# Attention pipeline rework: softmax scale moved to the exponential, two-slot rope buffer, three-slot attention-output ring, reordered Pool and PE periods

A Trainium2 kernel in raw Bass, reviewed for correctness before it was run.

## The reference

~~~python
import numpy as np
import jax
import jax.numpy as jnp
def _softmax(x, axis=-1):
    return jax.nn.softmax(x, axis=axis)
def _gelu(x):
    return jax.nn.gelu(x, approximate=True)
def _silu(x):
    return jax.nn.silu(x)
def _sigmoid(x):
    return jax.nn.sigmoid(x)
def _layernorm(x, axis=-1, eps=1e-05):
    m = jnp.mean(x, axis=axis, keepdims=True)
    v = jnp.var(x, axis=axis, keepdims=True)
    return (x - m) / jnp.sqrt(v + eps)
def _scatter_add(tgt, idx, src, axis=0):
    return tgt.at[idx].add(src)
def _segment_sum(src, seg, n):
    return jax.ops.segment_sum(src, seg, n)
kernel_name = 'mk_macaron_d1_jaxref_r8_55cd96'
def setup_inputs(seed: int=0):
    np.random.seed(seed)
    _w = jnp.asarray
    def _L0_attn_setup():
        import jax, jax.numpy as jnp
        import numpy as np
        DIM = 128
        HEADS = 16
        DIM_HEAD = 64
        NUM_FREQS = 16
        INNER = HEADS * DIM_HEAD
        def rotate_half(x):
            x1 = x[..., ::2]
            x2 = x[..., 1::2]
            return jnp.concatenate((-x2, x1), axis=-1)
        def rope_fourier_cache(seq_len, head_dim, num_freqs):
            freqs = 10000.0 ** (-jnp.arange(0, head_dim, 2, dtype=jnp.float32) / head_dim)
            pos = jnp.arange(seq_len, dtype=jnp.float32)[:, None]
            angles = pos * freqs
            sin = jnp.sin(angles)
            cos = jnp.cos(angles)
            sin = jnp.stack([sin, sin], axis=-1).reshape(seq_len, head_dim)
            cos = jnp.stack([cos, cos], axis=-1).reshape(seq_len, head_dim)
            ffreqs = jnp.arange(1, num_freqs + 1, dtype=jnp.float32)
            p = jnp.arange(seq_len, dtype=jnp.float32)[:, None]
            fourier = jnp.concatenate([jnp.sin(p * ffreqs), jnp.cos(p * ffreqs)], axis=-1)
            return (sin, cos, fourier)
        key = jax.random.key(seed)
        ks = jax.random.split(key, 6)
        b, n = (4, 256)
        x = jax.random.normal(ks[0], (b, n, DIM), dtype=jnp.float32)
        w_qkv = jax.random.normal(ks[1], (3 * INNER, DIM), dtype=jnp.float32) * DIM ** (-0.5)
        w_fproj = jax.random.normal(ks[2], (DIM_HEAD, 2 * NUM_FREQS), dtype=jnp.float32) * (2 * NUM_FREQS) ** (-0.5)
        b_fproj = jax.random.normal(ks[3], (DIM_HEAD,), dtype=jnp.float32) * 0.02
        w_out = jax.random.normal(ks[4], (DIM, INNER), dtype=jnp.float32) * INNER ** (-0.5)
        b_out = jax.random.normal(ks[5], (DIM,), dtype=jnp.float32) * 0.02
        return {'x': x, 'w_qkv': w_qkv, 'w_fproj': w_fproj, 'b_fproj': b_fproj, 'w_out': w_out, 'b_out': b_out}
    _L0_attn_in = _L0_attn_setup()
    def _L0_ffn_setup():
        import math
        import jax, jax.numpy as jnp
        import numpy as np
        B, S, H = (4, 256, 128)
        E, K, I = (8, 2, 128)
        NSH = 2
        CF, RSF = (1.25, 1.0)
        key = jax.random.key(seed)
        ks = jax.random.split(key, 8)
        w = lambda k, sh: jax.random.normal(k, sh, dtype=jnp.float32) * 0.02
        return {'hidden_states': jax.random.normal(ks[0], (B, S, H), dtype=jnp.float32), 'gate_w': w(ks[1], (E, H)), 'we_gate': w(ks[2], (E, I, H)), 'we_up': w(ks[3], (E, I, H)), 'we_down': w(ks[4], (E, H, I)), 'ws_gate': w(ks[5], (NSH * I, H)), 'ws_up': w(ks[6], (NSH * I, H)), 'ws_down': w(ks[7], (H, NSH * I))}
    _L0_ffn_in = _L0_ffn_setup()
    _d = {'L0_attn_x': _L0_attn_in['x'], 'L0_attn_w_qkv': _L0_attn_in['w_qkv'], 'L0_attn_w_fproj': _L0_attn_in['w_fproj'], 'L0_attn_b_fproj': _L0_attn_in['b_fproj'], 'L0_attn_w_out': _L0_attn_in['w_out'], 'L0_attn_b_out': _L0_attn_in['b_out'], 'L0_ffn_gate_w': _L0_ffn_in['gate_w'], 'L0_ffn_we_gate': _L0_ffn_in['we_gate'], 'L0_ffn_we_up': _L0_ffn_in['we_up'], 'L0_ffn_we_down': _L0_ffn_in['we_down'], 'L0_ffn_ws_gate': _L0_ffn_in['ws_gate'], 'L0_ffn_ws_up': _L0_ffn_in['ws_up'], 'L0_ffn_ws_down': _L0_ffn_in['ws_down']}
    _x0 = _d['L0_attn_x']
    _d['L0_attn_x'] = jax.random.normal(jax.random.fold_in(jax.random.key(seed), 1), (8, 512, 128), dtype=_x0.dtype)
    del _x0
    return _d
def reference(L0_attn_x, L0_attn_w_qkv, L0_attn_w_fproj, L0_attn_b_fproj, L0_attn_w_out, L0_attn_b_out, L0_ffn_gate_w, L0_ffn_we_gate, L0_ffn_we_up, L0_ffn_we_down, L0_ffn_ws_gate, L0_ffn_ws_up, L0_ffn_ws_down):
    def _L0_attn_ref(x, w_qkv, w_fproj, b_fproj, w_out, b_out):
        import jax, jax.numpy as jnp
        import numpy as np
        DIM = 128
        HEADS = 16
        DIM_HEAD = 64
        NUM_FREQS = 16
        INNER = HEADS * DIM_HEAD
        def rotate_half(x):
            x1 = x[..., ::2]
            x2 = x[..., 1::2]
            return jnp.concatenate((-x2, x1), axis=-1)
        def rope_fourier_cache(seq_len, head_dim, num_freqs):
            freqs = 10000.0 ** (-jnp.arange(0, head_dim, 2, dtype=jnp.float32) / head_dim)
            pos = jnp.arange(seq_len, dtype=jnp.float32)[:, None]
            angles = pos * freqs
            sin = jnp.sin(angles)
            cos = jnp.cos(angles)
            sin = jnp.stack([sin, sin], axis=-1).reshape(seq_len, head_dim)
            cos = jnp.stack([cos, cos], axis=-1).reshape(seq_len, head_dim)
            ffreqs = jnp.arange(1, num_freqs + 1, dtype=jnp.float32)
            p = jnp.arange(seq_len, dtype=jnp.float32)[:, None]
            fourier = jnp.concatenate([jnp.sin(p * ffreqs), jnp.cos(p * ffreqs)], axis=-1)
            return (sin, cos, fourier)
        b, n, _ = x.shape
        scale = DIM_HEAD ** (-0.5)
        qkv = x @ w_qkv.T
        q, k, v = jnp.split(qkv, 3, axis=-1)
        def to_heads(t):
            return t.reshape(b, n, HEADS, DIM_HEAD).transpose(0, 2, 1, 3)
        q, k, v = (to_heads(q), to_heads(k), to_heads(v))
        sin, cos, fourier = rope_fourier_cache(n, DIM_HEAD, NUM_FREQS)
        fenc = fourier @ w_fproj.T + b_fproj
        fenc = fenc[None, None]
        q = q * cos + rotate_half(q) * sin + fenc
        k = k * cos + rotate_half(k) * sin + fenc
        dots = jnp.einsum('bhid,bhjd->bhij', q, k) * scale
        attn = jax.nn.softmax(dots, axis=-1)
        out = jnp.einsum('bhij,bhjd->bhid', attn, v)
        out = out.transpose(0, 2, 1, 3).reshape(b, n, INNER)
        return out @ w_out.T + b_out
    def _L0_ffn_ref(hidden_states, gate_w, we_gate, we_up, we_down, ws_gate, ws_up, ws_down):
        import math
        import jax, jax.numpy as jnp
        import numpy as np
        B, S, H = (4, 256, 128)
        E, K, I = (8, 2, 128)
        NSH = 2
        CF, RSF = (1.25, 1.0)
        orig_shape = hidden_states.shape
        x = hidden_states.reshape(-1, H)
        N = x.shape[0]
        logits = x.astype(jnp.float32) @ gate_w.astype(jnp.float32).T
        scores = jax.nn.softmax(logits, axis=-1)
        topk_w, topk_idx = jax.lax.top_k(scores, K)
        topk_w = topk_w / (topk_w.sum(-1, keepdims=True) + 1e-20) * RSF
        capacity = math.ceil(CF * N * K / E)
        flat = topk_idx.reshape(-1)
        one_hot = jax.nn.one_hot(flat, E, dtype=jnp.int32)
        pos = jnp.cumsum(one_hot, axis=0) - 1
        pos_tok = jnp.take_along_axis(pos, flat[:, None], axis=1)[:, 0]
        keep = (pos_tok < capacity).reshape(N, K)
        topk_w = topk_w * keep.astype(topk_w.dtype)
        comb = jnp.zeros((N, E), jnp.float32).at[jnp.arange(N)[:, None], topk_idx].add(topk_w)
        g = jnp.einsum('nh,eih->nei', x, we_gate)
        u = jnp.einsum('nh,eih->nei', x, we_up)
        eo = jnp.einsum('nei,ehi->neh', jax.nn.silu(g) * u, we_down)
        y = jnp.einsum('neh,ne->nh', eo, comb)
        sh = jax.nn.silu(x @ ws_gate.T) * (x @ ws_up.T) @ ws_down.T
        return (y + sh).reshape(orig_shape)
    x = L0_attn_x
    x = x + 0.5 * _L0_ffn_ref(_layernorm(x, axis=-1), L0_ffn_gate_w, L0_ffn_we_gate, L0_ffn_we_up, L0_ffn_we_down, L0_ffn_ws_gate, L0_ffn_ws_up, L0_ffn_ws_down)
    x = x + _L0_attn_ref(_layernorm(x, axis=-1), L0_attn_w_qkv, L0_attn_w_fproj, L0_attn_b_fproj, L0_attn_w_out, L0_attn_b_out)
    x = x + 0.5 * _L0_ffn_ref(_layernorm(x, axis=-1), L0_ffn_gate_w, L0_ffn_we_gate, L0_ffn_we_up, L0_ffn_we_down, L0_ffn_ws_gate, L0_ffn_ws_up, L0_ffn_ws_down)
    return x
_drawn_inputs = setup_inputs
def setup_inputs(seed=0):
    import zlib
    import numpy as np
    out = dict(_drawn_inputs(seed))
    spreads = {}
    factors = {'L0_attn_b_fproj': 8.0,
     'L0_ffn_gate_w': 8.0,
     'L0_ffn_we_gate': 8.0,
     'L0_ffn_we_up': 8.0,
     'L0_ffn_we_down': 8.0,
     'L0_ffn_ws_gate': 7.103,
     'L0_ffn_ws_up': 7.023,
     'L0_ffn_ws_down': 7.053,
     'L0_attn_b_out': 2.684}
    for name, (base, spread) in spreads.items():
        noise = np.random.default_rng([zlib.crc32(name.encode()), seed]).standard_normal(out[name].shape)
        drawn = base * np.exp(spread * noise) if base else spread * noise
        out[name] = jnp.asarray(drawn.astype(out[name].dtype))
    for name, factor in factors.items():
        out[name] = (out[name] * factor).astype(out[name].dtype)
    return out
~~~

## The kernel before

This version passed the check below.

Parts that the change does not touch are left out, as marked.

~~~python
from contextlib import ExitStack
import concourse.bass as bass
from concourse import mybir
F32 = mybir.dt.float32
F32R = mybir.dt.float32r
BF16 = mybir.dt.bfloat16
I32 = mybir.dt.int32
ALU = mybir.AluOpType
ACT = mybir.ActivationFunctionType
AX = mybir.AxisListType
P = 128
B, T, D = 8, 512, 128
TT = T // P
HEADS, DH = 16, 64
INNER = HEADS * DH
PAIRS = HEADS // 2
NF = 32
E, NSH, TOPK = 8, 2, 2
GROUPS = NSH + E
CAPACITY = -(-5 * B * T * TOPK // (4 * E))
EPS = 1e-5
QSCALE = DH ** -0.5
QK = 2
NH = 5
SETS = 3
SPLIT3 = 3
RSQRT_MAGIC = 0x5F3759DF
NEWTON = 3
ROUTE_STEPS = 21
LN_STAGES = 7 + 3 * NEWTON
LN_STEPS = TT + 7 + 2 + 4 * NEWTON + TT - 1
# ... lines 32 to 42 left out
def macaron(nc, x, w_gate_up, w_down, gate_t, w_qk, w_v, w_out, b_out, fproj, bproj,
            rope, fourier, consts, consts_b, sel, rows, out):
    with ExitStack() as ctx:
        def sb(name, shape, dt=F32):
            return ctx.enter_context(nc.sbuf_tensor(name, shape, dt))
        def sem(name):
            return ctx.enter_context(nc.semaphore(name))
# ... lines 50 to 55 left out
        gate_hi = sb("gate_hi", [P, E], F32R)
        gate_lo = sb("gate_lo", [P, E], F32R)
        qk_hi = sb("qk_hi", [P, PAIRS, QK, P], F32R)
        qk_lo = sb("qk_lo", [P, PAIRS, QK, P], F32R)
        v_hi = sb("v_hi", [P, INNER], F32R)
        v_lo = sb("v_lo", [P, INNER], F32R)
        wo = sb("wo", [P, PAIRS, D])
        bo = sb("bo", [P, D])
        rope_t = sb("rope_t", [P, 2, T])
        fenc = sb("fenc", [P, 2, T])
        ident = sb("ident", [P, P])
        ident_b = sb("ident_b", [P, P], BF16)
        before_b = sb("before_b", [P, P], BF16)
        ones_b = sb("ones_b", [P, P], BF16)
        lower = sb("lower", [P, E, E])
        sel_b = sb("sel_b", [P, E, P], BF16)
        x2_hi = sb("x2_hi", [P, 2, T], F32R)
        x2_lo = sb("x2_lo", [P, 2, T], F32R)
        xn = sb("xn", [P, TT, D])
# ... lines 75 to 78 left out
        rs = sb("rs", [P, TT])
        rsi = sb("rsi", [P, TT], I32)
        nt = sb("nt", [P, 3, TT])
        work = sb("work", [P, 3 * 4096])
        v_all = work[:, 0:4096].rearrange("p (t n) -> p t n", t=TT)
        pt = work[:, 4096:].rearrange("p (g k n) -> p g k n", g=2, k=TT)
        st_qk = work[:, 0:PAIRS * QK * P].rearrange("p (a b n) -> p a b n", a=PAIRS, b=QK)
        st_v = work[:, 4096:4096 + INNER]
        st_gu = work[:, 4096 + INNER:4096 + INNER + 2 * GROUPS * P]
        o_t = sb("o_t", [P, 4, T])
        act_g, prod = o_t[:, 0:2, :], o_t[:, 2:4, :]
        comb_t = sb("comb_t", [P, T], BF16)
        route = sb("route", [P, 8, TT, E])
        rec_all = sb("rec_all", [P, 2, T])
        pairs = rec_all[:, 0].rearrange("p (n m) -> p n m", n=2)
        pair_gt, pair_ge = (pairs[:, n].rearrange("p (t a e) -> p t a e", t=TT, a=E) for n in range(2))
        small = sb("small", [P, 8, TT])
        mask_b = sb("mask_b", [P, TT, E], BF16)
        count_b = sb("count_b", [P, E], BF16)
        count = sb("count", [P, E])
        tile_n = sb("tile_n", [P, E])
        comb3 = sb("comb3", [P, TT, SPLIT3, E], BF16)
        qk_h = sb("qk_h", [P, SETS, QK, T], F32R)
        qk_l = sb("qk_l", [P, SETS, QK, T], F32R)
        hid_hi, hid_lo = qk_h[:, SETS - 1], qk_l[:, SETS - 1]
        turn = sb("turn", [P, QK, T])
        side = sb("side", [P, QK, T])
        side_turned = sb("side_turned", [P, QK, T])
        neg_max = sb("neg_max", [P, 2, P])
        own_rows = sb("own_rows", [P, TT])
        shift = sb("shift", [P, 2, T], F32R)
        ones_r = sb("ones_r", [P, P], F32R)
        ones_f = sb("ones_f", [P, 32])
        o_raw = sb("o_raw", [P, 2, T])
        den_rows = sb("den_rows", [P, T])
        den_c = sb("den_c", [P, 2, 2, TT])
        den_sum = sb("den_sum", [P, 2, TT])
        rec_c = sb("rec_c", [P, 2, 2, TT])
        den_d = nc.dram_tensor("den_d", (B * PAIRS, 4, T), F32).ap()
        rec_d = nc.dram_tensor("rec_d", (B * PAIRS, 2, T), F32).ap()
        st_down = work[:, 4096 + INNER + 2 * GROUPS * P:4096 + INNER + 3 * GROUPS * P]
        free = 4096 + INNER + 3 * GROUPS * P
        fourier_s, fproj_s = work[0:NF, free:free + T], work[0:NF, free + T:free + T + P]
        bproj_s = sb("bproj_s", [P, 1])
        banks = ctx.enter_context(nc.psum_tensor("banks", [P, 8, T], F32))
        bank = [banks[:, i, :] for i in range(8)]
# ... lines 125 to 132 left out
        def setup_sync(sp):
# ... lines 134 to 138 left out
            sp.dma_start(fproj_s, fproj).then_inc(in_fourier, 16)
            sp.dma_start(bproj_s[:], bproj).then_inc(in_fourier, 16)
            sp.dma_start(lower[:].rearrange("p a b -> p (a b)"), consts[1][:, 0:E * E]).then_inc(in_small, 16)
            sp.dma_start(st_down, w_down).then_inc(in_ffn, 16)
# ... lines 143 to 145 left out
            for b in range(1, B):
                sp.dma_start(x_tok[:, b], x[b].rearrange("(t p) d -> p t d", p=P)).then_inc(in_x, 16)
            sp.dma_start(work[:, 0:PAIRS * QK * P], w_qk).then_inc(in_att, 16)
            sp.dma_start(st_v, w_v).then_inc(in_att, 16)
            sp.dma_start(wo[:].rearrange("p g d -> p (g d)"), w_out).then_inc(in_att, 16)
            sp.dma_start(rope_t[:].rearrange("p a t -> p (a t)"), rope).then_inc(in_att, 16)
            sp.dma_start(bo[:], b_out).then_inc(in_att, 16)
            sp.dma_start(own_rows[:], rows).then_inc(in_att, 16)
        def setup_act(act):
            act.wait_ge(in_first, 32)
            nc.scalar.activation(gate_hi[:], gate_w[:], ACT.Copy).then_inc(w_hi_ready, 1)
            act.wait_ge(in_fourier, 48)
            act.wait_ge(fenc_ps, 1)
            nc.scalar.activation(fenc[:, 1, :], bank[6][:], ACT.Identity, bias=bproj_s[:, 0:1]).then_inc(fenc_ready, 1)
            act.wait_ge(fenc_ready, 1)
            nc.scalar.activation(fenc[:, 0, :], fenc[:, 1, :], ACT.Copy, scale=QSCALE).then_inc(fenc_ready, 1)
        def ffn_weights_high(act):
            act.wait_ge(in_ffn, 32)
            nc.scalar.activation(gu_hi[:].rearrange("p g n -> p (g n)"), st_gu, ACT.Copy).then_inc(w_hi_ready, 1)
            nc.scalar.activation(down_hi[:].rearrange("p g n -> p (g n)"), st_down, ACT.Copy).then_inc(w_hi_ready, 1)
        def setup_dve(dve):
            nc.vector.memset(ones_b[:], 1.0).then_inc(consts_ready, 1)
            nc.vector.memset(comb_t[:], 0.0).then_inc(consts_ready, 1)
            nc.vector.memset(neg_max[:], 0.0).then_inc(consts_ready, 1)
            nc.vector.memset(ones_f[:], 1.0).then_inc(consts_ready, 1)
            nc.vector.memset(ones_r[:].bitcast(F32), 1.0).then_inc(consts_ready, 1)
        def gate_low(dve):
            dve.wait_ge(w_hi_ready, 1)
            nc.vector.tensor_tensor(gate_lo[:], gate_w[:], gate_hi[:], ALU.subtract).then_inc(w_lo_ready, 1)
        def gate_up_low(dve):
            dve.wait_ge(w_hi_ready, 2)
            nc.vector.tensor_tensor(gu_lo[:].rearrange("p g n -> p (g n)"), st_gu,
                                    gu_hi[:].rearrange("p g n -> p (g n)"), ALU.subtract).then_inc(w_lo_ready, 1)
        def down_low(dve):
            dve.wait_ge(w_hi_ready, 3)
            nc.vector.tensor_tensor(down_lo[:].rearrange("p g n -> p (g n)"), st_down,
                                    down_hi[:].rearrange("p g n -> p (g n)"), ALU.subtract).then_inc(w_lo_ready, 1)
        def setup_pe(pe):
            pe.wait_ge(in_fourier, 48)
            nc.tensor.matmul(bank[6][:], fproj_s, fourier_s, start=True, stop=True).then_inc(fenc_ps, 1)
        def norm_stage(steps, n, xb):
            even, odd = stats[:, :, 0:3], stats[:, :, 3:6]
# ... lines 188 to 225 left out
        def ffn(tag, last, follow=None):
# ... lines 227 to 231 left out
            G, U, C = (bank[0], bank[1]), (bank[2], bank[3]), (bank[4], bank[5])
            Y, M = bank[6], bank[7]
            YT = C[1]
# ... lines 235 to 239 left out
            LAG_Y = 4
            OPEN = 4
            NORM_EARLY_AT = {5: range(0, 1), 6: range(1, 4), 7: range(4, 7), 8: range(7, 9), 9: range(9, 11)}
            NORM_AT = {0: range(11, 13), 1: range(13, 15), 2: range(15, 16)}
            NORM_FIRST_AT = {0: range(0, 4), 1: range(4, 10), 2: range(10, 16)}
            ROUTE_EARLY_AT = {6: range(0, 2), 7: range(2, 5), 8: range(5, 6), 9: range(6, 8)}
            ROUTE_AT = {0: range(8, 14), 1: range(14, 20)}
            FRONT_AT, GATE_AT, LOGITS_AT, EXP_AT, POSITIONS_AT, COMBINE_AT = 4, 6, 6, 7, 2, 3
# ... lines 248 to 268 left out
            def pe(pe):
# ... lines 270 to 285 left out
                def gate_up(b, k, before, more):
                    if k == 0:
                        pe.wait_ge(s["x_lo_ready"], b + 1)
                    for dst, j, read, done in ((G[k % 2], 0, "silu", "gate_ps"),
# ... lines 290 to 294 left out
                        for n, (w, a) in enumerate(((gu_hi, x2_hi), (gu_lo, x2_hi), (gu_hi, x2_lo))):
                            ins = nc.tensor.matmul(dst[:], w[:, j + k, :], of_batch(a, b),
                                                   start=(n == 0), stop=(n == 2))
                        ins.then_inc(s[done], 1)
                def positions(b):
                    pe.wait_ge(s["masks"], b + 1)
# ... lines 301 to 325 left out
                def project(b, k, before):
# ... lines 327 to 329 left out
                    for n, (w, a) in enumerate(((down_hi, hid_hi), (down_lo, hid_hi), (down_hi, hid_lo))):
                        ins = nc.tensor.matmul(Y[:], w[:, k, :], a[:, k % 2, :], start=(k == 0 and n == 0),
                                               stop=(k == GROUPS - 1 and n == 2))
                    ins.then_inc(s["y_ps"], 1)
                def transpose_y(b):
                    pe.wait_ge(s["y_copied"], b)
# ... lines 336 to 350 left out
                def step(b, k, before, more):
                    gate_up(b, k, before, more)
                    if k == LAG_Y - 1 and not before:
                        pe.wait_ge(w_lo_ready, 3)
                    if k == COMBINE_AT:
                        combine_t(b)
# ... lines 357 to 373 left out
                front(0)
                pe.wait_ge(w_lo_ready, 1)
                gate(0)
                turn_logits(0)
                pe.wait_ge(in_small, 16 * 4)
                pe.wait_ge(consts_ready, 5)
                pe.wait_ge(w_lo_ready, 2)
                pe.wait_ge(fenc_ready, 1)
                groups(pe, step, end)
            def act(act):
                def x_high(b):
                    act.wait_ge(s["xt_ps"], b + 1)
                    nc.scalar.activation(xh(b), M[:], ACT.Copy).then_inc(s["x_hi_ready"], 1)
                def copy_logits(b):
                    act.wait_ge(s["logits_t"], b + 1)
                    nc.scalar.activation(log_t, M[:], ACT.Copy).then_inc(s["logits_copied"], 1)
                def exponentials(b):
                    act.wait_ge(s["shifted"], b + 1)
                    nc.scalar.activation(route[:, 1], route[:, 0], ACT.Exp).then_inc(s["exps"], 1)
                def silu(b, k, before):
                    act.wait_ge(s["gate_ps"], group(b, k + 1))
                    if before or k >= 2:
                        act.wait_ge(s["gated"], group(b, k - 1))
                    nc.scalar.activation(act_g[:, k % 2, :], G[k % 2][:], ACT.Silu).then_inc(s["silu"], 1)
                def hidden_high(b, k, before):
                    if k < NSH:
# ... lines 400 to 402 left out
                    if before or k >= 2:
                        act.wait_ge(s["y_ps"], group(b, k - 1))
                    nc.scalar.activation(hid_hi[:, k % 2, :], hid[:, k % NH, :], ACT.Copy)\
                      .then_inc(s["hid_hi_ready"], 1)
                def copy_y(b):
                    act.wait_ge(s["y_ps"], b * GROUPS)
                    nc.scalar.activation(y_f, Y[:], ACT.Copy, scale=0.5).then_inc(s["y_copied"], 1)
                def step(b, k, before, more):
                    silu(b, k, before)
# ... lines 412 to 437 left out
            def dve(dve):
# ... lines 439 to 442 left out
                def x_low(b):
                    dve.wait_ge(s["x_hi_ready"], b + 1)
                    nc.vector.tensor_tensor(xl(b), M[:], xh(b),
                                            ALU.subtract).then_inc(s["x_lo_ready"], 1)
                def route_stage(n, b):
                    tt, ts = nc.vector.tensor_tensor, nc.vector.tensor_scalar
# ... lines 449 to 452 left out
                    elif n == 1:
                        tt(big(0), logits, per_e(small_t(0)), ALU.subtract).then_inc(s["shifted"], 1)
                    elif n == 2:
                        dve.wait_ge(s["exps"], b + 1)
# ... lines 457 to 500 left out
                    else:
                        tt(comb3[:, :, 2, :], big(7), comb3[:, :, 1, :], ALU.subtract).then_inc(s["comb_parts"], 1)
                def combine_ready(b, before):
                    dve.wait_ge(s["comb_ps"], b + 1)
# ... lines 505 to 507 left out
                def gated(b, k, before):
# ... lines 509 to 518 left out
                    nc.vector.tensor_tensor(dst, act_g[:, k % 2, :], U[k % 2][:],
                                            ALU.mult).then_inc(s["gated"], 1)
                def weighted(b, k):
                    dve.wait_ge(s["weight_ps"], b * E + (k - NSH + 1))
# ... lines 523 to 525 left out
                    nc.vector.tensor_tensor(hid[:, k % NH, :], prod[:, k % 2, :], C[k % 2][:],
                                            ALU.mult).then_inc(s["hidden"], 1)
                def residual(b):
                    dve.wait_ge(s["yt_ps"], b)
# ... lines 530 to 579 left out
                dve.wait_ge(in_small, 16 * 4)
                dve.wait_ge(w_lo_ready, 2)
                for k in (7, 8, 9):
                    norm_and_route((), 1, ROUTE_EARLY_AT[k], 0)
# ... lines 584 to 596 left out
                end(B)
            def pool(pool):
                def hidden_low(b, k, before):
                    pool.wait_ge(s["hid_hi_ready"], group(b, k + 1))
                    if before or k >= 2:
                        pool.wait_ge(s["y_ps"], group(b, k - 1))
                    nc.gpsimd.tensor_tensor(hid_lo[:, k % 2, :], hid[:, k % NH, :], hid_hi[:, k % 2, :],
                                            ALU.subtract).then_inc(s["hid_lo_ready"], 1)
                after_attention(pool)
                for k in range(2):
# ... lines 607 to 623 left out
        def attention():
# ... lines 625 to 631 left out
            S = [banks[:, 2 * i:2 * i + 2, :] for i in range(2)]
            M2 = banks[:, 4:6, :]
            O, J = bank[6], bank[7]
            OWN = (slice(0, DH), slice(DH, P))
            Q, K = 0, 1
            N = B * PAIRS
            YS = N // 2
            W_ALL = 3 + PAIRS + 2
            FILL_AT = 5
            EARLY_FRONT, EARLY_K, EARLY_Q = 5, 7, 8
            PERIODS = range(-3, N + 4)
            NORM_U = (3, 5, 6, 7)
            def at_least(eng, sem_, n):
                if n > 0:
                    eng.wait_ge(sem_, n)
            def exists(g):
                return 0 <= g < N
            def value_tile(p):
                n = p + 3
                return (n // (2 * TT), n // TT % 2, n % TT) if 0 <= n < B * 2 * TT else None
            def ys_before(p):
                return min(max((p - 3) // 2, 0), YS)
            def y_at(p):
                return (p - 4) // 2 if p % 2 == 0 and 0 <= p - 4 < N else None
            def front_at(p):
                return (p + 4) // PAIRS if (p + 4) % PAIRS == 0 and 1 <= (p + 4) // PAIRS < B else None
            def qk_high(act, b):
                act.wait_ge(in_att, 16 * 6)
                pair = bass.ds(b, 1)
                nc.scalar.activation(qk_hi[:, pair, K], st_qk[:, pair, K], ACT.Copy)
                nc.scalar.activation(qk_hi[:, pair, Q], st_qk[:, pair, Q], ACT.Copy,
                                     scale=QSCALE).then_inc(w_hi_ready, 1)
            def qk_low(dve, b):
                dve.wait_ge(w_hi_ready, b + 4)
                pair = bass.ds(b, 1)
                nc.vector.tensor_tensor(qk_lo[:, pair, K], st_qk[:, pair, K], qk_hi[:, pair, K], ALU.subtract)
                nc.vector.scalar_tensor_tensor(qk_lo[:, pair, Q], st_qk[:, pair, Q], QSCALE,
                                               qk_hi[:, pair, Q], ALU.mult, ALU.subtract).then_inc(w_lo_ready, 1)
            def early_pe(pe, k):
                if k == EARLY_FRONT:
                    pe.wait_ge(ffn1["xn_ready"], B + 1)
                    front(0)
                if k == EARLY_K:
                    pe.wait_ge(w_lo_ready, 4)
                    pe.wait_ge(s["x_lo_ready"], 1)
                    project(0, K).then_inc(s["k_ps"], 1)
                if k == EARLY_Q:
                    pe.wait_ge(s["k_roped"], 1)
                    project(0, Q).then_inc(s["q_ps"], 1)
            def early_act(act, k):
                if k in (FILL_AT + 1, FILL_AT + 2):
                    cols = slice((k - FILL_AT - 1) * T, (k - FILL_AT) * T)
                    nc.scalar.activation(v_hi[:, cols], st_v[:, cols], ACT.Copy).then_inc(w_hi_ready, 1)
                if k == EARLY_FRONT:
                    act.wait_ge(s["xt_ps"], 1)
                    nc.scalar.activation(x2_hi[:, 0], J, ACT.Copy).then_inc(s["x_hi_ready"], 1)
            def early_dve(dve, k):
                if k in (FILL_AT + 1, FILL_AT + 2):
                    cols = slice((k - FILL_AT - 1) * T, (k - FILL_AT) * T)
                    dve.wait_ge(w_hi_ready, 3 + PAIRS + k - FILL_AT)
                    nc.vector.tensor_tensor(v_lo[:, cols], st_v[:, cols], v_hi[:, cols],
                                            ALU.subtract).then_inc(w_lo_ready, 1)
                if k == EARLY_FRONT:
                    x_low(dve, 0)
# ... lines 696 to 699 left out
            def front(b):
                for t in range(TT):
                    ins = nc.tensor.transpose(J[:, t * P:(t + 1) * P], xn[:, t, :], ident[:])
                ins.then_inc(s["xt_ps"], 1)
            def project(g, part):
                x = g // PAIRS % 2
                for n, (w, a) in enumerate(((qk_hi, x2_hi), (qk_lo, x2_hi), (qk_hi, x2_lo))):
                    ins = nc.tensor.matmul(J, w[:, g % PAIRS, part, :], a[:, x], start=(n == 0), stop=(n == 2))
                return ins
            def x_low(dve, b):
                dve.wait_ge(s["x_hi_ready"], b + 1)
                nc.vector.tensor_tensor(x2_lo[:, b % 2], J, x2_hi[:, b % 2],
                                        ALU.subtract).then_inc(s["x_lo_ready"], 1)
            def rope(dve, g, part, projected, done):
                dve.wait_ge(projected, g + 1)
                at_least(dve, s["low"], g)
                nc.vector.tensor_tensor(turn[:, part], J, rope_t[:, 0, :], ALU.mult)
                nc.vector.tensor_tensor(side[:, part], J, rope_t[:, 1, :], ALU.mult).then_inc(done, 1)
            def pe(pe):
                def values(p):
                    b, half, t = value_tile(p)
                    cols, tok = slice(half * T, (half + 1) * T), slice(t * P, (t + 1) * P)
                    if p == PERIODS[0]:
                        pe.wait_ge(w_lo_ready, W_ALL)
                    pe.wait_ge(s["x_lo_ready"], b + 1)
                    pe.wait_ge(s["q_roped"], min(max(p + 3, 1), N))
                    at_least(pe, s["v_ready"], p + 3)
                    at_least(pe, s["shift_ready"], min(p + 1, N))
                    for n, (a, w) in enumerate(((x2_hi, v_hi), (x2_lo, v_hi), (x2_hi, v_lo))):
                        ins = nc.tensor.matmul(J, a[:, b % 2, tok], w[:, cols], start=(n == 0), stop=(n == 2))
                    ins.then_inc(s["v_ps"], 1)
                def maxima(g, qt):
                    if qt == 0:
                        pe.wait_ge(s["k_high"], g + 1)
                        pe.wait_ge(s["q_high"], g + 1)
                    at_least(pe, s["maxes"], g * TT + qt)
                    for h in range(2):
# ... lines 737 to 739 left out
                def turn_maxima(g, p):
# ... lines 741 to 743 left out
                    pe.wait_ge(s["q_roped"], min(p + 3, N))
                    nc.tensor.transpose(J[:, 0:P], neg_max[:, g % 2, :], ident[:]).then_inc(s["shift_ps"], 1)
                def scores(g, kt):
                    n = g * TT + kt
                    if kt == 0:
                        pe.wait_ge(s["low"], g + 1)
                    at_least(pe, s["probs"], n - 1)
                    keys = slice(kt * P, (kt + 1) * P)
# ... lines 752 to 761 left out
                def apply_v(g, kt):
                    if kt == 0:
                        pe.wait_ge(s["probs"], (g + 1) * TT)
                        pe.wait_ge(s["v_ready"], min(g + TT, B * 2 * TT) if g % PAIRS else g + TT)
                        at_least(pe, s["den_copied"], g)
# ... lines 767 to 773 left out
                def denominators(g):
                    pe.wait_ge(s["o_copied"], g + 1)
                    for kt in range(TT):
                        for h in range(2):
                            c = 32 * (2 * h + kt % 2)
                            ins = nc.tensor.matmul(O[c:c + 32, :], ones_f[:], pt[:, g % 2, kt, h * T:(h + 1) * T],
                                                   start=(kt < 2), stop=(kt >= 2))
                    ins.then_inc(s["den_ps"], 1)
                def project_out(i, p):
                    pe.wait_ge(s["o_ready"], 2 * i + 2)
                    pe.wait_ge(s["den_copied"], min(p, N))
                    at_least(pe, s["y_done"], i)
                    for t in range(TT):
                        for a in range(2):
                            g = 2 * i + a
                            ins = nc.tensor.matmul(O[:, t * P:(t + 1) * P], o_t[:, g % 4, t * P:(t + 1) * P],
                                                   wo[:, g % PAIRS, :], start=(a == 0), stop=(a == 1))
                    ins.then_inc(s["y_ps"], 1)
                def period(p):
                    new, nxt, last = p + 2, p + 1, p - 1
                    if exists(p):
                        scores(p, 0)
                    if exists(new) and new > 0:
                        pe.wait_ge(s["x_lo_ready"], new // PAIRS + 1)
                        pe.wait_ge(s["v_ready"], p + 3)
                        at_least(pe, s["shift_ready"], p + 1)
                        project(new, K).then_inc(s["k_ps"], 1)
                    if exists(last):
                        apply_v(last, 0)
                    if exists(new) and new > 0:
                        pe.wait_ge(s["k_roped"], new + 1)
                        project(new, Q).then_inc(s["q_ps"], 1)
                    if exists(nxt):
                        if nxt == 0:
                            pe.wait_ge(ffn1["x_done"], B)
                        maxima(nxt, 0)
                    if exists(p):
                        scores(p, 1)
                    if exists(last):
                        apply_v(last, 1)
                    if exists(nxt):
                        maxima(nxt, 1)
                    if exists(last):
                        apply_v(last, 2)
                        apply_v(last, 3)
                    if exists(p):
                        scores(p, 2)
                    if exists(nxt):
                        maxima(nxt, 2)
                    if value_tile(p):
                        values(p)
                    if exists(last):
                        denominators(last)
                    if exists(p):
                        scores(p, 3)
                    if exists(nxt):
                        maxima(nxt, 3)
                    if front_at(p) is not None:
                        pe.wait_ge(s["xn_ready"], front_at(p))
                        pe.wait_ge(s["v_ready"], p + 4)
                        front(front_at(p))
                    if y_at(p) is not None:
                        project_out(y_at(p), p)
                    if exists(nxt):
                        turn_maxima(nxt, p)
                for p in PERIODS:
                    period(p)
            def act(act):
                def x_high(b):
                    act.wait_ge(s["xt_ps"], b + 1)
                    nc.scalar.activation(x2_hi[:, b % 2], J, ACT.Copy).then_inc(s["x_hi_ready"], 1)
                def values(p):
                    b, half, t = value_tile(p)
                    act.wait_ge(s["v_ps"], p + 4)
                    at_least(act, s["o_ps"], (b - 1) * PAIRS + (half + 1) * TT)
                    nc.scalar.activation(v_all[:, t, half * T:(half + 1) * T], J, ACT.Copy).then_inc(s["v_ready"], 1)
                def exponentials(g, kt):
                    act.wait_ge(s["scores"], g * TT + kt + 1)
                    if kt == 0:
                        at_least(act, s["den_ps"], g - 1)
                    nc.scalar.activation(pt[:, g % 2, kt, :], S[kt % 2].rearrange("p h q -> p (h q)"),
                                         ACT.Exp).then_inc(s["probs"], 1)
                def high(g, part, summed, done):
                    act.wait_ge(summed, g + 1)
                    nc.scalar.activation(qk_h[:, g % SETS, part], turn[:, part], ACT.Copy).then_inc(done, 1)
                def copy_o(g):
                    act.wait_ge(s["o_ps"], g + 1)
                    at_least(act, s["o_ready"], g - 1)
                    nc.scalar.activation(o_raw[:, g % 2], O, ACT.Copy).then_inc(s["o_copied"], 1)
                def copy_den(g):
                    act.wait_ge(s["den_ps"], g + 1)
                    at_least(act, s["den_out"], 16 * g)
                    nc.scalar.activation(den_rows[:], O, ACT.Copy).then_inc(s["den_copied"], 1)
                def period(p):
                    new, nxt, last = p + 2, p + 1, p - 1
                    if exists(p):
                        exponentials(p, 0)
# ... lines 871 to 889 left out
            def dve(dve):
                def maxima(g, qt):
                    dve.wait_ge(s["max_ps"], g * TT + qt + 1)
                    if qt == 0:
# ... lines 894 to 896 left out
                def spread_maxima(g):
                    dve.wait_ge(s["shift_ps"], g + 1)
                    at_least(dve, s["scores"], (g - 1) * TT)
                    nc.vector.tensor_tensor(shift[:, g % 2, :].rearrange("p (t q) -> p t q", t=TT),
                                            J[:, 0:P].unsqueeze(1).broadcast_to([P, TT, P]),
                                            own_rows[:].unsqueeze(2).broadcast_to([P, TT, P]),
                                            ALU.mult).then_inc(s["shift_ready"], 1)
                def reciprocals(g):
                    dve.wait_ge(s["den_in"], 16 * (g + 1))
# ... lines 906 to 910 left out
                def residual(i):
                    b = 2 * i // PAIRS
                    dve.wait_ge(s["y_ps"], i + 1)
                    dve.wait_ge(s["bias_added"], b + 1)
                    xb = x_tok[:, b].rearrange("p t d -> p (t d)")
# ... lines 916 to 924 left out
                def period(p):
# ... lines 926 to 942 left out
                    norm(p, 7)
                    if exists(nxt):
                        maxima(nxt, 3)
                    if front_at(p) is not None:
                        x_low(dve, front_at(p))
                    if exists(nxt):
                        spread_maxima(nxt)
                assert len(NORM_U) * TT == LN_STAGES
                dve.wait_ge(ffn1["x_done"], B)
                for p in PERIODS:
                    period(p)
            def pool(pool):
                def fourier_part(g, part, roped, n):
                    pool.wait_ge(roped, g + 1)
                    nc.gpsimd.tensor_tensor(turn[:, part], turn[:, part], fenc[:, part, :],
                                            ALU.add).then_inc(s["with_fourier"], 1)
                def turned_part(g, part, done, n):
                    pool.wait_ge(s["turned"], 64 * (g + 1))
                    pool.wait_ge(s["with_fourier"], 2 * g + n)
                    nc.gpsimd.tensor_tensor(turn[:, part], turn[:, part], side_turned[:, part],
                                            ALU.add).then_inc(done, 1)
                def low(g, part, high):
                    pool.wait_ge(high, g + 1)
                    return nc.gpsimd.tensor_tensor(qk_l[:, g % SETS, part], turn[:, part], qk_h[:, g % SETS, part],
                                                   ALU.subtract)
                def normalise(g):
                    pool.wait_ge(rec_in[g % 2], 32 * (g // 2 + 1))
                    pool.wait_ge(s["o_copied"], g + 1)
                    at_least(pool, s["y_ps"], (g - 4) // 2 + 1)
                    nc.gpsimd.tensor_tensor(o_t[:, g % 4], o_raw[:, g % 2], rec_all[:, g % 2],
                                            ALU.mult).then_inc(s["o_ready"], 1)
                def bias(b):
                    if b:
                        pool.wait_ge(s["xn_ready"], b)
                    nc.gpsimd.tensor_tensor(x_tok[:, b], x_tok[:, b], bo[:].unsqueeze(1).broadcast_to([P, TT, D]),
                                            ALU.add).then_inc(s["bias_added"], 1)
                def period(p):
                    new = p + 2
                    if exists(p) and p % PAIRS == 1:
                        bias(p // PAIRS)
                    if exists(new):
                        fourier_part(new, K, s["k_roped"], 1)
                        fourier_part(new, Q, s["q_roped"], 2)
                        turned_part(new, K, s["k_sum"], 1)
                        turned_part(new, Q, s["q_sum"], 2)
                    if exists(p - 2):
                        normalise(p - 2)
                    if exists(new):
                        low(new, K, s["k_high"])
                        low(new, Q, s["q_high"]).then_inc(s["low"], 1)
                pool.wait_ge(fenc_ready, 2)
                pool.wait_ge(ffn1["x_done"], B)
                for p in PERIODS:
                    period(p)
            def sync(sp):
                half = DH // 2
                def turn_partitions(g):
                    sp.wait_ge(s["k_roped"], g + 1)
                    sp.wait_ge(s["q_roped"], g + 1)
                    for h in range(2):
                        for a in range(2):
                            first = h * DH + a * half
                            sp.dma_start(side_turned[first:first + half],
                                         side[h * DH + 1 - a:(h + 1) * DH:2]).then_inc(s["turned"], 16)
                def reciprocals_out(g):
                    sp.wait_ge(s["rec_ready"], g + 1)
                    sp.dma_start(rec_d[g].rearrange("h (p c) -> p h c", p=P), rec_c[:, g % 2]).then_inc(s["rec_out"], 16)
                def reciprocals_in(g):
                    sp.wait_ge(s["rec_out"], 16 * (g + 1))
                    at_least(sp, s["o_ready"], g - 1)
                    for h in range(2):
                        sp.dma_start(rec_all[h * DH:(h + 1) * DH, g % 2],
                                     rec_d[g, h:h + 1].broadcast_to([DH, T])).then_inc(rec_in[g % 2], 16)
                def den_in(g):
# ... lines 1017 to 1060 left out
        @block.gpsimd
        def _(pool):
            ffn1["gpsimd"](pool)
            att["gpsimd"](pool)
            ffn2["gpsimd"](pool)
def kernel(L0_attn_x, L0_attn_w_qkv, L0_attn_w_fproj, L0_attn_b_fproj, L0_attn_w_out, L0_attn_b_out,
# ... lines 1067 to 1122 left out
    for name, v in arrays.items():
        v = np.ascontiguousarray(v)
        inputs[f"in_{name}"] = v
        args.append(nc.dram_tensor(f"in_{name}", v.shape, mybir.dt.from_np(v.dtype), kind="ExternalInput").ap())
    out = nc.dram_tensor("out", (B, T, D), F32, kind="ExternalOutput").ap()
# ... lines 1128 to 1131 left out
~~~

## The change

The query scale leaves the weights and the Fourier term and goes into the Exp activation, so one `fenc` plane and one activation/subtract pair per weight pair serve both Q and K. The SBUF freed by halving `fenc` and cutting `o_t` to three slots pays for a second `turn` slot, which lets rope of the next pair start before the previous pair's low part has been taken. Pool now runs `low` ahead of `normalise`, and PE issues the last `maxima` tile before the denominators, to shorten the chain into the next scores. FFN scratch `prod` moves into the second `turn` slot.

~~~diff
--- before.py
+++ after.py
@@ -61,9 +61,9 @@
         v_lo = sb("v_lo", [P, INNER], F32R)
         wo = sb("wo", [P, PAIRS, D])
         bo = sb("bo", [P, D])
         rope_t = sb("rope_t", [P, 2, T])
-        fenc = sb("fenc", [P, 2, T])
+        fenc = sb("fenc", [P, T])
         ident = sb("ident", [P, P])
         ident_b = sb("ident_b", [P, P], BF16)
         before_b = sb("before_b", [P, P], BF16)
         ones_b = sb("ones_b", [P, P], BF16)
@@ -84,10 +84,9 @@
         pt = work[:, 4096:].rearrange("p (g k n) -> p g k n", g=2, k=TT)
         st_qk = work[:, 0:PAIRS * QK * P].rearrange("p (a b n) -> p a b n", a=PAIRS, b=QK)
         st_v = work[:, 4096:4096 + INNER]
         st_gu = work[:, 4096 + INNER:4096 + INNER + 2 * GROUPS * P]
-        o_t = sb("o_t", [P, 4, T])
-        act_g, prod = o_t[:, 0:2, :], o_t[:, 2:4, :]
+        o_t = sb("o_t", [P, 3, T])
         comb_t = sb("comb_t", [P, T], BF16)
         route = sb("route", [P, 8, TT, E])
         rec_all = sb("rec_all", [P, 2, T])
         pairs = rec_all[:, 0].rearrange("p (n m) -> p n m", n=2)
@@ -100,11 +99,12 @@
         comb3 = sb("comb3", [P, TT, SPLIT3, E], BF16)
         qk_h = sb("qk_h", [P, SETS, QK, T], F32R)
         qk_l = sb("qk_l", [P, SETS, QK, T], F32R)
         hid_hi, hid_lo = qk_h[:, SETS - 1], qk_l[:, SETS - 1]
-        turn = sb("turn", [P, QK, T])
+        turn = sb("turn", [P, 2, QK, T])
         side = sb("side", [P, QK, T])
         side_turned = sb("side_turned", [P, QK, T])
+        act_g, prod = o_t[:, 0:2, :], turn[:, 1]
         neg_max = sb("neg_max", [P, 2, P])
         own_rows = sb("own_rows", [P, TT])
         shift = sb("shift", [P, 2, T], F32R)
         ones_r = sb("ones_r", [P, P], F32R)
@@ -155,11 +155,9 @@
             act.wait_ge(in_first, 32)
             nc.scalar.activation(gate_hi[:], gate_w[:], ACT.Copy).then_inc(w_hi_ready, 1)
             act.wait_ge(in_fourier, 48)
             act.wait_ge(fenc_ps, 1)
-            nc.scalar.activation(fenc[:, 1, :], bank[6][:], ACT.Identity, bias=bproj_s[:, 0:1]).then_inc(fenc_ready, 1)
-            act.wait_ge(fenc_ready, 1)
-            nc.scalar.activation(fenc[:, 0, :], fenc[:, 1, :], ACT.Copy, scale=QSCALE).then_inc(fenc_ready, 1)
+            nc.scalar.activation(fenc[:], bank[6][:], ACT.Identity, bias=bproj_s[:, 0:1]).then_inc(fenc_ready, 1)
         def ffn_weights_high(act):
             act.wait_ge(in_ffn, 32)
             nc.scalar.activation(gu_hi[:].rearrange("p g n -> p (g n)"), st_gu, ACT.Copy).then_inc(w_hi_ready, 1)
             nc.scalar.activation(down_hi[:].rearrange("p g n -> p (g n)"), st_down, ACT.Copy).then_inc(w_hi_ready, 1)
@@ -657,17 +655,14 @@
                 return (p + 4) // PAIRS if (p + 4) % PAIRS == 0 and 1 <= (p + 4) // PAIRS < B else None
             def qk_high(act, b):
                 act.wait_ge(in_att, 16 * 6)
                 pair = bass.ds(b, 1)
-                nc.scalar.activation(qk_hi[:, pair, K], st_qk[:, pair, K], ACT.Copy)
-                nc.scalar.activation(qk_hi[:, pair, Q], st_qk[:, pair, Q], ACT.Copy,
-                                     scale=QSCALE).then_inc(w_hi_ready, 1)
+                nc.scalar.activation(qk_hi[:, pair], st_qk[:, pair], ACT.Copy).then_inc(w_hi_ready, 1)
             def qk_low(dve, b):
                 dve.wait_ge(w_hi_ready, b + 4)
                 pair = bass.ds(b, 1)
-                nc.vector.tensor_tensor(qk_lo[:, pair, K], st_qk[:, pair, K], qk_hi[:, pair, K], ALU.subtract)
-                nc.vector.scalar_tensor_tensor(qk_lo[:, pair, Q], st_qk[:, pair, Q], QSCALE,
-                                               qk_hi[:, pair, Q], ALU.mult, ALU.subtract).then_inc(w_lo_ready, 1)
+                nc.vector.tensor_tensor(qk_lo[:, pair], st_qk[:, pair], qk_hi[:, pair],
+                                        ALU.subtract).then_inc(w_lo_ready, 1)
             def early_pe(pe, k):
                 if k == EARLY_FRONT:
                     pe.wait_ge(ffn1["xn_ready"], B + 1)
                     front(0)
@@ -711,10 +706,11 @@
                 nc.vector.tensor_tensor(x2_lo[:, b % 2], J, x2_hi[:, b % 2],
                                         ALU.subtract).then_inc(s["x_lo_ready"], 1)
             def rope(dve, g, part, projected, done):
                 dve.wait_ge(projected, g + 1)
-                at_least(dve, s["low"], g)
-                nc.vector.tensor_tensor(turn[:, part], J, rope_t[:, 0, :], ALU.mult)
+                at_least(dve, s["low"], g - 1)
+                at_least(dve, s["turned"], 64 * g)
+                nc.vector.tensor_tensor(turn[:, g % 2, part], J, rope_t[:, 0, :], ALU.mult)
                 nc.vector.tensor_tensor(side[:, part], J, rope_t[:, 1, :], ALU.mult).then_inc(done, 1)
             def pe(pe):
                 def values(p):
                     b, half, t = value_tile(p)
@@ -785,9 +781,9 @@
                     at_least(pe, s["y_done"], i)
                     for t in range(TT):
                         for a in range(2):
                             g = 2 * i + a
-                            ins = nc.tensor.matmul(O[:, t * P:(t + 1) * P], o_t[:, g % 4, t * P:(t + 1) * P],
+                            ins = nc.tensor.matmul(O[:, t * P:(t + 1) * P], o_t[:, g % 3, t * P:(t + 1) * P],
                                                    wo[:, g % PAIRS, :], start=(a == 0), stop=(a == 1))
                     ins.then_inc(s["y_ps"], 1)
                 def period(p):
                     new, nxt, last = p + 2, p + 1, p - 1
@@ -821,14 +817,14 @@
                     if exists(nxt):
                         maxima(nxt, 2)
                     if value_tile(p):
                         values(p)
+                    if exists(nxt):
+                        maxima(nxt, 3)
                     if exists(last):
                         denominators(last)
                     if exists(p):
                         scores(p, 3)
-                    if exists(nxt):
-                        maxima(nxt, 3)
                     if front_at(p) is not None:
                         pe.wait_ge(s["xn_ready"], front_at(p))
                         pe.wait_ge(s["v_ready"], p + 4)
                         front(front_at(p))
@@ -851,12 +847,12 @@
                     act.wait_ge(s["scores"], g * TT + kt + 1)
                     if kt == 0:
                         at_least(act, s["den_ps"], g - 1)
                     nc.scalar.activation(pt[:, g % 2, kt, :], S[kt % 2].rearrange("p h q -> p (h q)"),
-                                         ACT.Exp).then_inc(s["probs"], 1)
+                                         ACT.Exp, scale=QSCALE).then_inc(s["probs"], 1)
                 def high(g, part, summed, done):
                     act.wait_ge(summed, g + 1)
-                    nc.scalar.activation(qk_h[:, g % SETS, part], turn[:, part], ACT.Copy).then_inc(done, 1)
+                    nc.scalar.activation(qk_h[:, g % SETS, part], turn[:, g % 2, part], ACT.Copy).then_inc(done, 1)
                 def copy_o(g):
                     act.wait_ge(s["o_ps"], g + 1)
                     at_least(act, s["o_ready"], g - 1)
                     nc.scalar.activation(o_raw[:, g % 2], O, ACT.Copy).then_inc(s["o_copied"], 1)
@@ -953,53 +949,54 @@
                     period(p)
             def pool(pool):
                 def fourier_part(g, part, roped, n):
                     pool.wait_ge(roped, g + 1)
-                    nc.gpsimd.tensor_tensor(turn[:, part], turn[:, part], fenc[:, part, :],
+                    nc.gpsimd.tensor_tensor(turn[:, g % 2, part], turn[:, g % 2, part], fenc[:],
                                             ALU.add).then_inc(s["with_fourier"], 1)
                 def turned_part(g, part, done, n):
                     pool.wait_ge(s["turned"], 64 * (g + 1))
                     pool.wait_ge(s["with_fourier"], 2 * g + n)
-                    nc.gpsimd.tensor_tensor(turn[:, part], turn[:, part], side_turned[:, part],
+                    nc.gpsimd.tensor_tensor(turn[:, g % 2, part], turn[:, g % 2, part], side_turned[:, part],
                                             ALU.add).then_inc(done, 1)
                 def low(g, part, high):
                     pool.wait_ge(high, g + 1)
-                    return nc.gpsimd.tensor_tensor(qk_l[:, g % SETS, part], turn[:, part], qk_h[:, g % SETS, part],
+                    return nc.gpsimd.tensor_tensor(qk_l[:, g % SETS, part], turn[:, g % 2, part], qk_h[:, g % SETS, part],
                                                    ALU.subtract)
                 def normalise(g):
                     pool.wait_ge(rec_in[g % 2], 32 * (g // 2 + 1))
                     pool.wait_ge(s["o_copied"], g + 1)
-                    at_least(pool, s["y_ps"], (g - 4) // 2 + 1)
-                    nc.gpsimd.tensor_tensor(o_t[:, g % 4], o_raw[:, g % 2], rec_all[:, g % 2],
+                    at_least(pool, s["y_ps"], (g - 3) // 2 + 1)
+                    nc.gpsimd.tensor_tensor(o_t[:, g % 3], o_raw[:, g % 2], rec_all[:, g % 2],
                                             ALU.mult).then_inc(s["o_ready"], 1)
                 def bias(b):
                     if b:
                         pool.wait_ge(s["xn_ready"], b)
                     nc.gpsimd.tensor_tensor(x_tok[:, b], x_tok[:, b], bo[:].unsqueeze(1).broadcast_to([P, TT, D]),
                                             ALU.add).then_inc(s["bias_added"], 1)
                 def period(p):
-                    new = p + 2
+                    new, nxt = p + 2, p + 1
                     if exists(p) and p % PAIRS == 1:
                         bias(p // PAIRS)
+                    if exists(nxt):
+                        low(nxt, K, s["k_high"])
+                        low(nxt, Q, s["q_high"]).then_inc(s["low"], 1)
+                    if exists(p - 3):
+                        normalise(p - 3)
                     if exists(new):
                         fourier_part(new, K, s["k_roped"], 1)
                         fourier_part(new, Q, s["q_roped"], 2)
                         turned_part(new, K, s["k_sum"], 1)
                         turned_part(new, Q, s["q_sum"], 2)
-                    if exists(p - 2):
-                        normalise(p - 2)
-                    if exists(new):
-                        low(new, K, s["k_high"])
-                        low(new, Q, s["q_high"]).then_inc(s["low"], 1)
-                pool.wait_ge(fenc_ready, 2)
+                pool.wait_ge(fenc_ready, 1)
                 pool.wait_ge(ffn1["x_done"], B)
                 for p in PERIODS:
                     period(p)
             def sync(sp):
                 half = DH // 2
                 def turn_partitions(g):
                     sp.wait_ge(s["k_roped"], g + 1)
                     sp.wait_ge(s["q_roped"], g + 1)
+                    at_least(sp, s["q_sum"], g)
                     for h in range(2):
                         for a in range(2):
                             first = h * DH + a * half
                             sp.dma_start(side_turned[first:first + half],
~~~

## The check

The check is the build for the chip, then a run in the instruction-level simulator with its race detector on. The run must end, and the outputs must be finite and agree with the reference within bounds. The ways it can end:

A. it passes
B. a data race: two accesses to the same memory (SBUF, PSUM or DRAM) that nothing orders, a PSUM bank conflict among them
C. a semaphore race: a wait that different increments can meet, or an increment or clear that is not ordered with a wait and can change what the wait sees
D. deadlock or hang: instructions wait on each other for ever, whether the build finds the cycle, the simulator stops, or the run times out
E. NaN or inf turns up in an output or on the way
F. wrong values: finite, but they differ from the reference by more than the check allows
G. a read of memory that was never written or still holds another tile's data, or an access out of bounds
H. the build refuses the kernel: no space, an operand or instruction that the hardware rules do not allow, or a check of the builder such as low-precision accumulation
I. the chip stops the program with an error

## The review, before the run

**Space.** `fenc` gives back 2 KiB per partition and `o_t` another 2 KiB. `turn` grows by 4 KiB, so the total is unchanged.

**`turn`, two slots.**
- `rope(g)` overwrites the slot of g-2. Its readers are Pool's fourier, turned and low parts and ACT's `high`.
- `at_least(dve, s["low"], g - 1)` means low(g-2) is done. `low` itself waited on `k_high` and `q_high`, so this is covered.

**`side` and `side_turned`, still one slot each.**
- The old `low >= g` wait covered both. The weaker wait no longer does, and two new waits replace it.
- `at_least(dve, s["turned"], 64 * g)` covers four DMAs of 16 each for every pair up to g-1, so `side` is free.
- `at_least(sp, s["q_sum"], g)` means both turned parts of g-1 have read `side_turned`.
- DMAs of two pairs are never in flight together on `turned`, because rope(g) needs all 64·g first. The count is unambiguous.

**`o_t`, three slots.**
- normalise(g) replaces g-3, which `project_out((g-3)//2)` reads, and the wait is `(g - 3) // 2 + 1`.
- g=0..2 give -1, 0, 0 and are skipped. g=3 and 4 give 1; g=5 and 6 give 2. All are right, and both sides index with `g % 3`.
- For odd g this waits on PE period g+1. That period needs only normalise(g-2), so no cycle forms.

**Pool order.**
- The sequence was fourier, turned, normalise(p-2), low(p+2). It is now fourier, turned, low(p+2), normalise(p-2), with `bias` ahead of `low`.
- normalise(g) therefore now follows low(g+4), and so follows ACT's high(g+4).
- ACT's copy_o(g+2) waits on normalise(g), so high(g+4) must come earlier on ACT. PE's maxima(g+4, 0) needs high(g+4) before the last apply_v(g+2), so the old order already required that.
- `reciprocals_in` and `project_out` need normalise no earlier than it now arrives.
- The last normalise, 63, falls at p=66, inside `PERIODS` (-3 to 67).
- `bias` waits on `xn_ready`, which is met several periods earlier.

**PE order.**
- maxima(nxt, 3) now precedes denominators(last). It uses banks 4 and 5 and waits on `maxes`. The denominators use bank 6.
- A cycle would need DVE to wait for the reciprocals of `last` before its maxima(nxt, 2). The old Pool order normalised p-2 in period p, which points to DVE taking reciprocals(p-2), whose denominators ran one PE period earlier. Part of the DVE period is not visible, so this place deserves the least trust.

**FFN aliases.**
- `prod` is `turn[:, 1]`. The early rope at the end of the first FFN is g=0 and writes slot 0 only. rope(1) runs on DVE, which is also the only user of `prod`, after the `x_done` wait.
- At the other end, pair 63 uses slot 1. high(63) → low(63) → scores(63) on PE precedes the second FFN's first gate matmul.
- `act_g` covers slots 0 and 1, and the last project_out reads 62%3=2 and 63%3=0. silu in the second FFN writes slot 0 only after `gate_ps`, from a PE matmul issued after project_out(31). The Trainium skill's TensorE page says matmuls finish in program order, so the read is complete.

**Counts.**
- `fenc_ready` now reaches 1. Pool waits for 1, and so does PE before it reuses bank 6.
- `w_hi_ready` and `w_lo_ready` still get one increment per pair.

**Shapes.** `qk_hi[:, pair]` and `st_qk[:, pair]` are both [P, 1, 2, 128], three free dims. `prod[:, k % 2, :]` stays [P, T]. All visible uses of `turn` and `fenc` were converted.

**Numerics.** QSCALE is 1/8, a power of two. The hi/lo split, Fourier term, maxima and shift all scale exactly. Exp applies the scale to scores with the shift already added, so the softmax is unchanged up to denormals.

**Uninitialised reads.** Each slot of `turn` and `o_t` is written before its first read.

Chances: A 86, B 4, C 1, D 5, E 0.5, F 1.5, G 0.5, H 1, I 0.5.
Forecast: A.

## The result

The version passed the check. It also gave the right result on a Trainium2 chip.

## An earlier try

An earlier version of this change failed with a data race:

~~~text
RaceCondition: Single-core race (core 0)
WRITE(side_turned) without proper synchronization with prior op READ(side_turned) which is DVE instruction #644, but this WRITE is only synchronized with DVE instructions through #642. The current op is SDMA packets on HWDGE queue of SP (qSPDynamicHW) engines 0,1,2,3,4,5,6,7,8,9,10,11,12,13,14,15 (#25 on engine 0).
Prior Instruction I-3691 : DVE TensorTensor wait:S[f1_hid_lo_ready]>=74 out=[dt.float32@work_set+6656:[[12288, 128], [1, 512]]] in=[dt.float32@side_turned_set:[[1024, 128], [1, 512]], dt.float32@banks_set+2048:[[4096, 128], [1, 512]]] op=AluOpType.mult  update:S[f1_hidden]++1
Current Instruction I-79 :  SP DMACopy wait:S[att_q_roped]>=1 out=[dt.float32@side_turned_set:[[1024, 32], [1, 1024]]] in=[dt.float32@side_set+1024:[[2048, 32], [1, 1024]]] queue=qSPDynamicHW mode=Copy oob_is_err=True cce_op=AluOpType.bypass single_packet=False ant_dge_precooked=False  update:S[att_turned]+=16
~~~

From that version to this one:

~~~diff
--- before.py
+++ after.py
@@ -97,19 +97,19 @@
         count = sb("count", [P, E])
         tile_n = sb("tile_n", [P, E])
         comb3 = sb("comb3", [P, TT, SPLIT3, E], BF16)
         qk_h = sb("qk_h", [P, SETS, QK, T], F32R)
         qk_l = sb("qk_l", [P, SETS, QK, T], F32R)
         hid_hi, hid_lo = qk_h[:, SETS - 1], qk_l[:, SETS - 1]
         turn = sb("turn", [P, 2, QK, T])
         side = sb("side", [P, QK, T])
         side_turned = sb("side_turned", [P, QK, T])
-        act_g, prod = o_t[:, 0:2, :], side_turned
+        act_g, prod = o_t[:, 0:2, :], turn[:, 1]
         neg_max = sb("neg_max", [P, 2, P])
         own_rows = sb("own_rows", [P, TT])
         shift = sb("shift", [P, 2, T], F32R)
         ones_r = sb("ones_r", [P, P], F32R)
         ones_f = sb("ones_f", [P, 32])
         o_raw = sb("o_raw", [P, 2, T])
         den_rows = sb("den_rows", [P, T])
         den_c = sb("den_c", [P, 2, 2, TT])
         den_sum = sb("den_sum", [P, 2, TT])
~~~

## Which parts matter

Each of these was run through the same check:

- the change without its part at lines 159 to 669 (from `nc.scalar.activation(fenc[:, 1, :], bank[6][:], ACT.Identity, bias=bpr`) of the kernel before: was refused by the build ("IndexError: too many indices for AP: access pattern is 2-dimensional, but 3 were indexed /   line 1130, in kernel: macaron(nc, *args, out) /   line 1045, in macaron: @block.scalar")
- the change without its part at lines 829 to 957 (from `if exists(nxt):`) of the kernel before: was refused by the build ("AssertionError: activation free size mismatch: AP[0] has 512 elements per partition, AP[1] has 1024 elements per partition /   line 1046, in _: att["scalar"](act) /   line 887, in act: period(p)")
- the change without its part at lines 980 to 1002 (from `new = p + 2`) of the kernel before: deadlocked ("DeadlockException: Deadlock detected! / simulate(): machine quiescent with 22 timeline(s) still parked — deadlock: /   core 0 I-13785: parked on SemWait { wait: SyncWait { sync_type: semaphore, id: 111, ant_name: Some("fenc_ready"), wait_mode: sem_ge_imm, wait_value: Some(2), wait_reg: None }, receive_overhead_ns: 8 }")

## Why

**The FFN scratch alias.** The earlier try decides this place. It had `prod` in `side_turned`. Pair 0 is roped on DVE before the first FFN's last products are finished. SP's DMA into `side_turned` waited on `att_q_roped` >= 1, which covered DVE only "through #642". DVE #644, past that point, read `prod` there, in a multiply waiting on `f1_hid_lo_ready` >= 74 of the 80 groups (B × GROUPS = 8 × 10).

With `prod = turn[:, 1]`, the early pair cannot reach the scratch. Pair 0 writes `turn[:, g % 2, part]` with g % 2 = 0, and its DMAs touch only `side` and `side_turned`. The first pair in slot 1 is pair 1. DVE ropes it after all its first-FFN work and after `dve.wait_ge(ffn1["x_done"], B)`. Choosing `turn[:, 0]` instead would have put pair 0's early rope on the scratch (not run).

**One slot of `side`, two of `turn`.** The old wait `low >= g` guarded `turn`, `side` and `side_turned` together. `at_least(dve, s["low"], g - 1)` now guards only the `turn` slot left by pair g-2. `at_least(dve, s["turned"], 64 * g)` holds rope(g) until the four DMAs of 16 each, for every earlier pair, have read `side`. `at_least(sp, s["q_sum"], g)` holds the next DMAs until Pool has added `side_turned` for pair g-1. Without either wait, that single-slot buffer could be overwritten while still being read (not run).

**Three slots of `o_t`.** normalise(g) replaces pair g-3, which `project_out((g-3)//2)` reads. The wait `(g - 3) // 2 + 1` gives 1, 1, 2, 2 for g = 3, 4, 5, 6. The old formula `(g - 4) // 2 + 1` gives 0, 1, 1, 2, one too few for odd g. For most odd g another path still orders the write: Pool issues low(g+4) first, which needs project(g+4, K), and PE issues that after the `project_out` in question. For g = 61 and 63 there is no low(g+4), so that path does not order normalise(g) after the matmuls that read pairs 58 and 60.

**Pool order.** normalise(g) now follows low(g+4), which needs ACT's high(g+4). ACT's copy_o(g+2) waits for normalise(g) through `at_least(act, s["o_ready"], g - 1)`. ACT must therefore issue high(g+4) before copy_o(g+2). PE already forced that: maxima(g+4, 0) waits on `k_high` and `q_high`, and precedes the last apply_v(g+2) in the same period. Since the version before passed, ACT must already have had this order.

**Counts and scale.** `fenc_ready` now gets one increment and Pool waits for 1. The run without the part at lines 980 to 1002 kept `pool.wait_ge(fenc_ready, 2)`. That wait heads Pool's attention code; the only visible increment stands in `setup_act`, in the setup code, and its second partner is gone. The parked wait asks for the value 2. This is a missing increment, not a cycle.

QSCALE left the Q weights and the Fourier plane and entered Exp once. It is 1/8, so the rescaling is exact apart from underflow. Leaving it in both places would scale Q twice (not run).

**What is not settled.** The other two runs with a part left out were refused by the build. One still indexed `fenc` with three indices. The other gave an activation 1024 elements where 512 were expected. They show that declarations and uses must change together, and nothing about ordering. No run isolates the Pool order, the earlier `maxima(nxt, 3)`, the `turned` and `q_sum` waits, or the `o_t` wait. Parts of the ACT, DVE and SP periods are left out above; there the passing run is the evidence.

## On a chip

The version also gave the right result on a Trainium2 chip, so the values are confirmed there for that run. A simulator pass by itself is no proof for the chip, and some waits between DVE's `prod` write and read are in left-out lines.

## The review in hindsight

The forecast was right. The step that decided it was the alias check: "The early rope at the end of the first FFN is g=0 and writes slot 0 only." The earlier try confirms that this was a dangerous place, because with `prod` in `side_turned` exactly that early pair raced with the FFN multiply.

The review also saw that one weakened wait had guarded three buffers, and it matched each of the two single-slot ones to a new wait. Its argument for the Pool order was sound because it used a dependency the passing version already had, instead of guessing at ACT's left-out lines.

It put the least trust in the PE reorder, where it had to infer DVE's order. No run above isolates that place, so the caution was fair. There is no real flaw to name.

## What to carry to other kernels

When scratch is aliased onto a buffer of a later phase, look for the early start of that phase and check which slot and which DMA it touches; in the earlier try nothing ordered a DMA write of the next phase after a read of the scratch. When a buffer gains a slot and its wait is loosened, list every other buffer the old wait guarded and give each its own wait. When one of two increments is removed, find every wait for the old count: one left at 2 hung the kernel.
